# A change to a kernel

A Trainium2 kernel in raw Bass. Each change is traced through the code before it is run; then its result is given, and at the end why.

## The inputs

From the reference program:

~~~python
kernel_name = 'mk_decoder_preln_d1_seqx_r8_5bb291'
~~~

The reference program's inputs, by name, type and shape:

~~~text
x: float32 [8, 256, 128]
ctx_1024: float32 [8, 256, 128]
L0_attn_norm_w: float32 [128]
L0_attn_Wq: float32 [128, 1024]
L0_attn_Wkv: float32 [128, 2048]
L0_attn_Wout: float32 [1024, 128]
L0_attn_Wg: float32 [128, 16]
L0_ffn_Wg: float32 [128, 12]
L0_ffn_Wup: float32 [12, 128, 512]
L0_ffn_bup: float32 [12, 512]
L0_ffn_Wdown: float32 [12, 512, 128]
L0_ffn_bdown: float32 [12, 128]
~~~

## The kernel

This version passes the check below. Parts that the changes do not touch are left out, as marked.

~~~python
from contextlib import ExitStack
import numpy as np
import concourse.bass as bass
from concourse import mybir
F32 = mybir.dt.float32
F32R = mybir.dt.float32r
BF16 = mybir.dt.bfloat16
I32 = mybir.dt.int32
ALU = mybir.AluOpType
ACT = mybir.ActivationFunctionType
AX = mybir.AxisListType
P = 128
B, S, D = 8, 256, 128
T = S // P
# ... lines 15 to 22 left out
N = B * S
# ... lines 24 to 26 left out
EARLY = -(-((B - 2) * S * TOPK - E * (SLOTS - 1)) // SLOTS)
SMALL = E - 1
NEXT = -(-((B - 1) * S * TOPK - E * (SLOTS - 1)) // SLOTS)
LATE = -(-(UNITS - HALVES * NEXT - SMALL) // HALVES)
BIG = NEXT + LATE
PLAIN = NEXT
TILES = BIG + SMALL
DEPTH = 6
CAP = N + SLOTS
PAD = 2 * S + SLOTS
# ... lines 37 to 51 left out
def retention_tables():
    half = RD // 2
    base = (np.arange(0, RD, 2, dtype=np.float32) + np.float32(0.4 * RD)) / np.float32(1.4 * RD)
    pos = np.arange(S, dtype=np.float32)
# ... lines 56 to 59 left out
    decay = gamma.astype(np.float64)[None, :] ** np.arange(S)[:, None]
    sign = np.tile([-1.0, 1.0], half)
    out = []
    for s, g in ((scale, decay), (1.0 / scale, 1.0 / decay)):
        for f, w in ((np.cos(angle), np.ones(RD)), (np.sin(angle), sign)):
            t = np.repeat(f.astype(np.float64) * s, 2, axis=1) * w
            out.append((g[:, :, None] * t[:, None, :]).reshape(S, RH * RD))
# ... lines 67 to 70 left out
def decoder(nc, x, ctx, norm_w, wq, wkv, wout, wg, f_wg, f_wup, f_bup, f_wdown, f_bdown, tables, out):
    with ExitStack() as stack:
# ... lines 73 to 88 left out
        xT_hi = sb("xT_hi", [P, S], F32R)
        xT_lo = sb("xT_lo", [P, S], F32R)
        xN = sb("xN", [P, S])
        xN_hi = sb("xN_hi", [P, S], F32R)
        xN_lo = sb("xN_lo", [P, S], F32R)
        qk = sb("qk", [P, 2, S])
# ... lines 95 to 124 left out
        scaleT = sb("scaleT", [P, 2, S])
# ... lines 126 to 135 left out
        xn3T = sb("xn3T", [P, S])
# ... lines 137 to 185 left out
        parts = sb("parts", [P, 2, E])
# ... lines 187 to 212 left out
            def early(name, shape):
                return first.enter_context(nc.sbuf_tensor(name, shape, F32R))
            kv_hi, kv_lo = early("kv_hi", [P, T, 2, HALF]), early("kv_lo", [P, T, 2, HALF])
            wv_hi, wv_lo = early("wv_hi", [P, H * DH]), early("wv_lo", [P, H * DH])
            wqk_hi, wqk_lo = early("wqk_hi", [P, 2, H * DH]), early("wqk_lo", [P, 2, H * DH])
        hT = sb("hT", [P, 2, HC, SLOTS])
        y_in = sb("y_in", [P, TOPK * FOUT * D])
        y_sb = sb("y_sb", [P, DEPTH, HALVES, D])
        wup_hi = sb("wup_hi", [P, 2, HID], F32R)
        wup_lo = sb("wup_lo", [P, 2, HID], F32R)
        xgT_hi = sb("xgT_hi", [P, 2, SLOTS], F32R)
        xgT_lo = sb("xgT_lo", [P, 2, SLOTS], F32R)
        xg = sb("xg", [P, DEPTH, HALVES, ROW])
        xgT_full = sb("xgT_full", [P, 2, SLOTS])
        SPANS = [slice(c * FOUT, (c + 1) * FOUT) for c in range(NT // FOUT - 1)] + [slice(n, n + T) for n in range(NT - FOUT, NT, T)]
        flat = p_sb[:, :, :, :].rearrange("p a h k -> p (a h k)"), pT[:, :, :, :].rearrange("p a h k -> p (a h k)")
        HALF_Y = TOPK * T * D
        y3 = [a.rearrange("p (n k d) -> p n k d", k=TOPK, d=D) for a in (
            wkv_sb[:, 0:2 * HALF_Y], y_in[:, :], flat[0][:, 0:2 * HALF_Y], flat[1][:, 0:HALF_Y], flat[1][:, HALF_Y:2 * HALF_Y])]
        kv_last = wkv_sb[:, :].rearrange("p (t a n) -> p t a n", t=T, a=2)
        spare = sb("spare", [P, 1])
        spare_p = sb("spare_p", [P, 3 + T * TOPK])
        sc = stack.enter_context(nc.psum_tensor("sc", [P, 3, 512], F32))
        zb = bank("zb")
        tb = [bank("tb_a"), bank("tb_b")]
        ob = bank("ob")
        xb = bank("xb")
        ffn_up = [[sc[:, 0, :], sc[:, 2, :]], tb]
        ffn_T = sc[:, 1, :]
        def halves(n):
            return HALVES if n < BIG else 1
        def results_before(n):
            return 16 * sum(halves(m) for m in range(n % DEPTH, n, DEPTH))
        def plain(n):
            return n < PLAIN or n >= BIG
        def wup_full(n):
            return wq_sb[:, n % 2 * HID:(n % 2 + 1) * HID]
        def place_of(n):
            if n < EARLY:
                return first_plan, n
            if n < NEXT:
                return next_plan, n - EARLY
            return (plan, n - NEXT) if n < BIG else (small_plan, n - BIG)
        def state_bank(b, half):
            return ob if b == B - 1 and half else xb
        def ffn_out(n):
            return ob if n > 1 and n % 2 == 0 else zb
        FIRST, SECOND, REST = slice(0, P), slice(P, 2 * P), slice(2 * P, H * DH)
        LAST_CHAIN = 3
        def turned(b, s):
            return b == 0 and s < PAIRS - 1 or b == B - 1 and s > 1
        def rows_done(b, s, per):
            return at(b, per * (PAIRS // 2), per * (s // 2 - (2 if s % 2 else 3)))
        def score_bank(w, h):
            return 1 if h else 2 * w
        def score_place(w, h):
            return score_bank(w, h) - w
        ld_x, ld_xs, ld_wq, ld_wk, ld_wv, ld_wo, ld_n, ld_g, ld_tab, ld_bd, ld_ctx, ld_up, ld_dn, stored = (
            sem(n) for n in ("ld_x", "ld_xs", "ld_wq", "ld_wk", "ld_wv", "ld_wo", "ld_n", "ld_g", "ld_tab", "ld_bd", "ld_ctx", "ld_up", "ld_dn", "stored"))
        row_out, row_in = ([sem(f"{name}{w}") for w in range(2)] for name in ("row_out", "row_in"))
        ld_e = [sem(f"ld_e{u}") for u in range(DEPTH)]
        scattered = [sem(f"scattered{u}") for u in range(DEPTH)]
        dispatched, padded, ld_y = sem("dispatched"), sem("padded"), [sem(f"ld_y{c}") for c in range(len(SPANS))]
        consts = sem("consts")
        consts_v = sem("consts_v")
        tables_ready = sem("tables_ready")
        pe_bup, a_bup, a_wqk = sem("pe_bup"), sem("a_bup"), sem("a_wqk")
        stat1 = sem("stat1")
        pe_S, pe_T, pe_PV, pe_Z, pe_XT, pe_G, pe_V, pe_OUT, pe_RET, pe_XN, pe_LG = (
            sem(n) for n in ("pe_S", "pe_T", "pe_PV", "pe_Z", "pe_XT", "pe_G", "pe_V", "pe_OUT",
                             "pe_RET", "pe_XN", "pe_LG"))
        v_nm, v_split, v_xlo, v_rg, v_norm, v_V, v_x1, v_x2, v_xn2, v_ret, v_xc3, v_xn3, v_lg, v_dl, v_xrn, v_chain = (
            sem(n) for n in ("v_nm", "v_split", "v_xlo", "v_rg", "v_norm", "v_V", "v_x1", "v_x2", "v_xn2", "v_ret", "v_xc3", "v_xn3",
                             "v_lg", "v_dl", "v_xrn", "v_chain"))
        a_P, a_PA, a_qk, a_hi_wv, a_PT, a_V, a_xT, a_xN, a_ge, a_xn3T, a_el = (
            sem(n) for n in ("a_P", "a_PA", "a_qk", "a_hi_wv", "a_PT", "a_V", "a_xT", "a_xN", "a_ge", "a_xn3T", "a_el"))
        a_kv, v_kv = sem("a_kv"), sem("v_kv")
        v_mean2, a_log1, a_guess1 = sem("v_mean2"), sem("a_log1"), sem("a_guess1")
        v_var, a_log, a_guess = sem("v_var"), sem("a_log"), sem("a_guess")
        p_kv, p_q, p_sum, p_ret, p_pack, p_keep, p_chain = (
            sem(n) for n in ("p_kv", "p_q", "p_sum", "p_ret", "p_pack", "p_keep", "p_chain"))
        pe_CNT, v_hit, v_filled, v_slot, v_pad, v_first, v_next, v_plan, v_fin = (sem(n) for n in ("pe_CNT", "v_hit", "v_filled", "v_slot", "v_pad", "v_first", "v_next", "v_plan", "v_fin"))
        f_row = sem("f_row")
        f_T, f_hi, f_w, f_xg, f_up, f_gelu, f_dn, f_y, f_out = (
            sem(n) for n in ("f_T", "f_hi", "f_w", "f_xg", "f_up", "f_gelu", "f_dn", "f_y", "f_out"))
        xs = nc.dram_tensor("tokens_by_expert", (ROWS, ROW), F32, kind="Internal").ap()
        scale_rows = nc.dram_tensor("scale_rows", (2, FLIP, P), F32, kind="Internal").ap()
        ys = nc.dram_tensor("results_by_token", (TOPK * N, D), F32, kind="Internal").ap()
        def at(b, per, k):
            if isinstance(b, tuple):
                return b[0] * per + (b[1] * per + k)
            return b * per + k
# ... lines 305 to 320 left out
        def _(sp):
# ... lines 322 to 336 left out
            def scale_row(b, s):
# ... lines 338 to 343 left out
                for h in range(2):
                    row = scale_rows[w, h * T:(h + 1) * T, :].rearrange("(a t) i -> a (t i)", a=1)
                    sp.dma_start(scaleT[h * DH:(h + 1) * DH, w, :], row.broadcast_to([DH, S])).then_inc(row_in[w], 16)
# ... lines 347 to 380 left out
            for n in range(NEXT, TILES):
# ... lines 382 to 386 left out
            reached = [[sp.value_load(landed[0:1, group, u:u + 1], min_val=results_before(BIG + u),
                                      max_val=results_before(TILES + (u - TILES) % DEPTH)) for u in range(DEPTH)] for group in range(3)]
# ... lines 389 to 401 left out
            for u in range(DEPTH):
                sp.wait_ge(scattered[u], results_before(TILES + (u - TILES) % DEPTH))
        @block.gpsimd
        def _(pool):
# ... lines 406 to 481 left out
            def retained(b, t):
                for half in range(2):
                    pool.wait_ge(v_ret, at(b, 4, 2 * t + half + 1))
# ... lines 485 to 598 left out
            for n in range(2, TILES):
                scatter(n)
        @block.scalar
        def _(act):
# ... lines 603 to 606 left out
            def high_q(c):
                act.activation(wqk_hi[:, 0, c], wq_sb[:, c], ACT.Copy, scale=SCALE).then_inc(a_wqk, 1)
            def high_k(c):
                act.activation(wqk_hi[:, 1, c], wkv_sb[:, c], ACT.Copy).then_inc(a_wqk, 1)
# ... lines 611 to 620 left out
            def xT_out(b):
                act.wait_ge(pe_XT, at(b, 1, 1))
                act.activation(xN[:, :], zb[:, S:2 * S], ACT.Copy, scale=normw_sb[:, 0:1])
                act.activation(xN_hi[:, :], zb[:, S:2 * S], ACT.Copy, scale=normw_sb[:, 0:1]).then_inc(a_xN, 1)
            def next_x(b):
# ... lines 626 to 628 left out
                act.activation(xT_hi[:, :], xN_hi[:, :], ACT.Copy)
                act.activation(xT_lo[:, :], xN_lo[:, :], ACT.Copy).then_inc(a_xT, 1)
            def qk_out(b, s):
                act.wait_ge(pe_Z, at(b, PAIRS, s + 1))
                act.activation(qk[:, :, :].rearrange("p h j -> p (h j)"), zb[:, :], ACT.Copy).then_inc(a_qk, 1)
            def probs(b, s):
                act.wait_ge(v_nm, at(b, PAIRS, s + 1))
                w = s % 2
                for h in (1, 0):
                    k, n = score_bank(w, h), score_place(w, h)
                    act.activation(p_sb[:, w, h, 0:P], sc[:, k, S:S + P], ACT.Exp, bias=nmx[:, w, 0, n:n + 1],
                                   accum_out=total[:, w, 0, h:h + 1])
                    act.activation(p_sb[:, w, h, P:3 * P], sc[:, k, 0:S], ACT.Exp, bias=nmx[:, w, 1, n:n + 1],
                                   accum_out=total[:, w, 1, h:h + 1]).then_inc(a_PA if h else a_P, 1)
            def pT_out(b, s):
# ... lines 644 to 646 left out
                for h in range(2):
                    ins = act.activation(pT[:, s % 2, h, 0:n], tb[h][:, 0:n], ACT.Copy)
                ins.then_inc(a_PT, 1)
            def v_out(b, n, src, t, half):
                act.wait_ge(pe_V, at(b, 4, n))
                act.activation(v_sb[:, t, half * 8:half * 8 + 8, 0:DH], src[:, :].rearrange("p (h d) -> p h d", h=8), ACT.Copy).then_inc(a_V, 1)
            def kv_high(b, t):
                act.wait_ge(p_kv, at(b, T, t + 1))
                act.activation(kv_hi[:, t, :, :], kv[:, t, :, :], ACT.Copy).then_inc(a_kv, 1)
            def step(cur, prev, nxt, s):
# ... lines 657 to 665 left out
                elif cur is not None and nxt is not None:
                    qk_out(nxt, 0)
                if prev is not None and s == 7:
                    act.wait_ge(pe_XN, at(prev, 1, 1))
                    act.activation(xn3T[:, :], xb[:, 0:S], ACT.Copy).then_inc(a_xn3T, 1)
                if cur is not None:
                    if s == 7 and nxt is not None:
                        next_x(nxt)
                    if s == 0:
                        act.wait_ge(pe_G, at(cur, 1, 1))
                        act.activation(gexp[:, :, :].rearrange("p t h -> p (t h)"), xb[:, 32:32 + T * H], ACT.Exp, scale=-1.0).then_inc(a_ge, 1)
# ... lines 677 to 681 left out
                if (w := lagged(cur, prev, s, 1)) and (s != 1 if cur is not None else s < 1):
                    pT_out(*w)
                if cur is not None:
                    if s == 1:
                        v_out(cur, 2, xb, 0, 0)
                        v_out(cur, 4, tb[1], 1, 0)
                if prev is not None:
                    if s == 7:
                        act.wait_ge(v_dl, at(prev, 1, 1))
                        act.activation(el[:, :, :], dl[:, :, :], ACT.Exp).then_inc(a_el, 1)
            act.wait_ge(ld_wq, 16)
            high_q(FIRST)
            first_root(0, 0, T)
            act.wait_ge(ld_wk, 16)
            high_k(FIRST)
            act.wait_ge(ld_n, 16)
            xT_out(0)
            high_q(SECOND)
            high_k(SECOND)
            qk_out(0, 0)
            next_x(0)
            high_q(REST)
            high_k(REST)
            for s in range(PAIRS):
                if s == 4:
                    act.wait_ge(pe_bup, 1)
                    act.activation(bup_sb[:, :, :].rearrange("p e c -> p (e c)"), xb[:, 0:E * HC], ACT.Copy).then_inc(a_bup, 1)
                    act.wait_ge(consts, 6)
                    act.wait_ge(consts_v, 1)
                    act.activation(tri_r[:, :], tri[:, :], ACT.Copy)
                    act.activation(ones_r[:, :], ones[:, :], ACT.Copy)
                step(0, None, 1, s)
                if s == 0:
                    act.wait_ge(ld_wv, 16)
                    act.activation(wv_hi[:, :], wkv_sb[:, H * DH:], ACT.Copy).then_inc(a_hi_wv, 1)
                if s == 1:
                    first_root(1, T, 2 * T)
                if s == 6:
                    first_root(2, 2 * T, NT)
            with act.Fori(0, B - 2) as i:
                for s in range(PAIRS):
                    step((i, 1), (i, 0), (i, 2), s)
            for s in range(PAIRS):
                step(B - 1, B - 2, None, s)
            expert = {}
            def gelu(n):
                for j in range(2):
                    act.wait_ge(f_up, 2 * n + j + 1)
                    w = halves(n) * P
                    for m in range(2):
                        c = 2 * j + m
                        ins = act.activation(hT[:, n % 2, c, 0:w], ffn_up[n % 2][j][:, m * w:(m + 1) * w],
                                             ACT.Gelu, bias=bup_sb[:, bass.ds(expert[n], 1), c:c + 1].rearrange("p a c -> p (a c)"))
                    ins.then_inc(f_gelu, 1)
            def up_high(n):
                table, k = place_of(n)
                if n == BIG:
                    act.wait_ge(v_plan, 2)
                if n == 0:
                    act.wait_ge(v_first, 1)
                    act.wait_ge(ld_up, 16)
                if n == EARLY:
                    act.wait_ge(v_next, 1)
                if n == NEXT:
                    act.wait_ge(v_plan, 1)
                expert[n] = act.value_load(table[0:1, 1, k:k + 1], min_val=0, max_val=E - 1)
                if n < BIG:
                    act.activation(wup_full(n) if plain(n) else wup_hi[:, n % 2, :], wup_all[:, bass.ds(expert[n], 1), :].rearrange("p a n -> p (a n)"), ACT.Copy).then_inc(f_w, 1)
            def tokens_high(n):
                act.wait_ge(f_T, n + 1)
                to = xgT_full if plain(n) else xgT_hi
                act.activation(to[:, n % 2, 0:halves(n) * P], ffn_T[:, 0:halves(n) * P], ACT.Copy).then_inc(f_hi, 1)
            def tile(n):
                if n == 0:
                    up_high(1)
                    tokens_high(1)
                    root(B - 1, 0)
                    act.preload_act_table_set(GELUS)
                    gelu(0)
                    return
                if n + 1 < TILES:
                    up_high(n + 1)
                    tokens_high(n + 1)
                gelu(n)
            up_high(0)
            pT_out(B - 1, PAIRS - 1)
            tokens_high(0)
            for n in range(LAST_CHAIN):
                tile(n)
            up_high(LAST_CHAIN + 1)
            tokens_high(LAST_CHAIN + 1)
            act.preload_act_table_set(ROOTS)
            root(B - 1, 1)
            act.wait_ge(pe_XN, B)
            act.activation(xn3T[:, :], xb[:, 0:S], ACT.Copy).then_inc(a_xn3T, 1)
            act.wait_ge(v_dl, B)
            act.activation(el[:, :, :], dl[:, :, :], ACT.Exp).then_inc(a_el, 1)
            act.preload_act_table_set(GELUS)
            gelu(LAST_CHAIN)
            for n in range(LAST_CHAIN + 1, TILES):
                tile(n)
        @block.tensor
        def _(pe):
            pe.wait_ge(consts, 1)
            def x_T(b):
                pe.wait_ge(v_xrn, at(b, 1, 1))
                for t in range(T):
                    ins = pe.transpose(zb[:, S + t * P:S + (t + 1) * P], xrn[:, t, :], ident[:, :])
                ins.then_inc(pe_XT, 1)
            def split_product(o, lhs, rhs, last):
                for n, (l, m) in enumerate(((0, 0), (0, 1), (1, 0))):
                    ins = pe.matmul(o, lhs[l], rhs[m], start=(n == 0), stop=(last and n == 2), skip_group_check=True)
                return ins
            def qk_of(b, s, nxt):
                if s == 0:
                    pe.wait_ge(v_xlo, at(b, 1, 1))
                if s == 1:
                    pe.wait_ge(a_xT, at(b, 1, 1))
                if nxt is not None and s == 5:
                    pe.wait_ge(a_xN, at(nxt, 1, 1))
                if b == 0 and s < 3:
                    pe.wait_ge(v_split, 2 * (s + 1))
                wait(pe, a_qk, at(b, PAIRS, s))
                if s == 3:
                    pe.wait_ge(v_V, at(b, 2, 1))
                c = slice(s * P, (s + 1) * P)
                for n in range(2):
                    ins = split_product(zb[:, n * S:(n + 1) * S], (wqk_hi[:, n, c], wqk_lo[:, n, c]),
                                        (xT_hi[:, :], xT_lo[:, :]) if s else (xN_hi[:, :], xN_lo[:, :]), True)
                ins.then_inc(pe_Z, 1)
            def scores(b, s):
                w = s % 2
                wait(pe, a_P, at(b, PAIRS, s - 1))
                if b == 0 and s == 0:
                    pe.wait_ge(consts, 6)
                    pe.wait_ge(consts_v, 5)
                for n in range(2):
                    for h in range(2):
                        if h and n == 0:
                            wait(pe, a_PA, at(b, PAIRS, s))
                        r = slice(h * DH, (h + 1) * DH)
                        pe.matmul(sc[:, score_bank(w, h), P:P + S].rearrange("p (a j) -> p a j", a=2)[:, :, n * DH:(n + 1) * DH],
                                  pick16[r, n, :], mask16[r, n, :, :], start=(n == 0), stop=False, skip_group_check=True)
                pe.wait_ge(a_qk, at(b, PAIRS, s + 1))
                for t, o, n in ((1, 0, S), (0, S, P)):
# ... lines 827 to 845 left out
            def weigh(b, s):
# ... lines 847 to 851 left out
                for t in range(T):
                    for h in range(2):
                        ins = pe.matmul(ob[h * DH:(h + 1) * DH, t * P:S], v_sb[:, t, 2 * s + h, :],
                                        pT[:, s % 2, h, t * S:(2 + t) * P], start=(t == 0), stop=(t == 1), skip_group_check=True)
                ins.then_inc(pe_PV, 1)
            def expert_biases():
                pe.wait_ge(ld_wo, 48)
                pe.wait_ge(a_V, 1)
                pe.transpose(xb[:, 0:E * HC], bup_rows[:, :], ident[0:E * HC, 0:E * HC]).then_inc(pe_bup, 1)
            def gates(b, older):
                if older is not None:
                    pe.wait_ge(v_lg, at(older, 1, 1))
                else:
                    pe.wait_ge(ld_g, 16)
                for t in range(T):
                    ins = pe.matmul(xb[:, 32 + t * H:32 + (t + 1) * H], xN[:, t * P:(t + 1) * P], wg_sb[:, :], start=True, stop=True)
                ins.then_inc(pe_G, 1)
            def values(b, prev):
                if b == 0:
                    pe.wait_ge(v_split, 7)
                plan = ((zb, 1, 1), (xb, 0, 0), (tb[0], 0, 1), (tb[1], 1, 0))
                for n, (dst, t, half) in enumerate(plan):
                    if n == 0:
                        pe.wait_ge(a_qk, at(b, PAIRS, 3))
                    if n == 1:
                        pe.wait_ge(a_ge, at(b, 1, 1))
                        if prev is not None:
                            pe.wait_ge(v_filled, at(prev, 1, 1))
                    if n == 2:
                        pe.wait_ge(a_PT, at(b, PAIRS, 1))
                    c, k = slice(t * P, (t + 1) * P), slice(half * 512, half * 512 + 512)
                    split_product(dst[:, :], (xT_hi[:, c], xT_lo[:, c]), (wv_hi[:, k], wv_lo[:, k]), True).then_inc(pe_V, 1)
            def project(cur, b, pairs):
                pe.wait_ge(a_bup, 1)
                if cur is not None:
                    pe.wait_ge(a_V, at(cur, 2, 1))
                else:
                    pe.wait_ge(v_filled, at(b, 1, 1))
                pe.wait_ge(v_norm, at(b, PAIRS, PAIRS))
                for s in pairs:
                    for t in range(T):
                        ins = pe.matmul(xb[:, t * P:(t + 1) * P], oT[:, s, t, :], wout_sb[:, s, :],
                                        start=(t == 0 and s == 0), stop=(s == PAIRS - 1), skip_group_check=True)
                return ins
            def state(b, t, half):
                n = 2 * t + half
                o = state_bank(b, half)
                if n == 0:
                    pe.wait_ge(v_x1, at(b, 1, 1))
                elif b != B - 1:
                    pe.wait_ge(v_ret, at(b, 4, n))
                elif n > 1:
                    pe.wait_ge(v_ret, at(b, 4, n - 1))
                if b == B - 1:
                    if n == 0:
                        pe.wait_ge(p_kv, at(b, T, T))
                    if t:
                        pe.matmul(o[:, :], ones[:, :], kv_last[:, 0, half, :], start=True, stop=False)
                    pe.matmul(o[:, :], tri[:, :], kv_last[:, t, half, :], start=(t == 0), stop=True).then_inc(pe_RET, 1)
                    return
                if half == 0:
                    pe.wait_ge(v_kv, at(b, T, t + 1))
                parts = [(tri_r, m, t) for m in (kv_hi, kv_lo)] + [(ones_r, m, 0) for m in (kv_hi, kv_lo) if t]
                for j, (w, m, u) in enumerate(parts):
                    ins = pe.matmul(o[:, :], w[:, :], m[:, u, half, :], start=(j == 0), stop=(j == len(parts) - 1))
                ins.then_inc(pe_RET, 1)
            def ffn_in(b):
                pe.wait_ge(v_xc3, at(b, 1, 1))
                pe.wait_ge(v_ret, at(b, 4, 4))
                for t in range(T):
                    ins = pe.transpose(xb[:, t * P:(t + 1) * P], xc3[:, t, :], ident[:, :])
                ins.then_inc(pe_XN, 1)
            def logits(b):
                pe.wait_ge(a_xn3T, at(b, 1, 1))
                for t in range(T):
                    ins = pe.matmul(xb[:, t * E:(t + 1) * E], xn3T[:, t * P:(t + 1) * P], fwg_sb[:, :], start=True, stop=True)
                ins.then_inc(pe_LG, 1)
            def counts(cur, b):
                pe.wait_ge(v_hit, at(b, 1, 1))
                if cur is not None:
                    pe.wait_ge(a_ge, at(cur, 1, 1))
                o = [xb[:, 64 + n * E:64 + (n + 1) * E] for n in range(3)]
                pe.matmul(o[0], tri16[:, :], hit16[:, 0, :], start=True, stop=True)
                pe.matmul(o[1], ones16[:, :], hit16[:, 0, :], start=True, stop=False)
                pe.matmul(o[1], tri16[:, :], hit16[:, 1, :], start=False, stop=True)
                pe.matmul(o[2], ones16[:, :], hit16[:, 0, :], start=True, stop=False)
                pe.matmul(o[2], ones16[:, :], hit16[:, 1, :], start=False, stop=True).then_inc(pe_CNT, 1)
            def step(cur, prev, nxt, older, s):
                if cur is not None:
                    scores(cur, s)
                if prev is not None:
                    if s in (4, 5):
                        state(prev, s - 4, 0)
                if cur is not None and s + 1 < PAIRS:
                    qk_of(cur, s + 1, nxt)
                elif cur is not None and nxt is not None:
                    qk_of(nxt, 0, None)
                if cur is not None and s == 0:
                    gates(cur, older)
                if prev is not None and s == 7:
                    ffn_in(prev)
                if (w := lagged(cur, prev, s, 1)) and (cur is not None or s < 1):
                    turn(*w)
                if s == 3 and nxt is not None:
                    pe.wait_ge(a_qk, at(cur, PAIRS, s + 2))
                    x_T(nxt)
                if prev is not None and s == 2:
                    project(cur, prev, range(PAIRS)).then_inc(pe_OUT, 1)
                if prev is not None and s == 7:
                    logits(prev)
                if (w := lagged(cur, prev, s, 2)) and (cur is not None or s < 2):
                    weigh(*w)
                if cur is not None:
                    if s == 1:
                        values(cur, prev)
                if prev is None and s == 3:
                    expert_biases()
                if prev is not None:
                    if s in (4, 5):
                        state(prev, s - 4, 1)
                if older is not None:
                    counts(cur, older)
            def batch(cur, prev, nxt):
                for s in range(1, PAIRS):
                    step(cur, prev, nxt, None, s)
                step(nxt, cur, None, prev, 0)
            def keep_warm(products):
                for _ in range(products):
                    pe.transpose(tb[0][:, 0:P], ident[:, :], ident[:, :])
            keep_warm(28)
            x_T(0)
            keep_warm(8)
            qk_of(0, 0, None)
            step(0, None, 1, None, 0)
            batch(0, None, 1)
            with pe.Fori(0, B - 2) as i:
                batch((i, 1), (i, 0), (i, 2))
            for s in range(1, PAIRS):
                step(B - 1, B - 2, None, None, s)
            def turn_tokens(n):
                u = n % DEPTH
                pe.wait_ge(ld_e[u], (n // DEPTH + 1) * 16)
                if n and plain(n - 1):
                    pe.wait_ge(f_hi, n)
                elif n:
                    pe.wait_ge(f_xg, n - PLAIN)
                for a in range(halves(n)):
                    ins = pe.transpose(ffn_T[:, a * P:(a + 1) * P], xg[:, u, a, 0:D], ident[:, :])
                ins.then_inc(f_T, 1)
            def up(n):
                if n >= PLAIN:
                    pe.wait_ge(f_xg, n + 1 - PLAIN)
                else:
                    pe.wait_ge(f_w, n + 1)
                if plain(n):
                    pe.wait_ge(f_hi, n + 1)
                wait(pe, f_gelu, 2 * (n - 1))
                for k in range(HC):
                    c = slice(k * P, (k + 1) * P)
                    if plain(n):
                        w = halves(n) * P
                        ins = pe.matmul(ffn_up[n % 2][k // 2][:, (k % 2) * w:(k % 2 + 1) * w], wup_full(n)[:, c], xgT_full[:, n % 2, 0:w],
                                        start=True, stop=True, skip_group_check=True)
                        if k % 2:
                            ins.then_inc(f_up, 1)
# ... lines 1017 to 1022 left out
            def down(n):
                if n == 0:
                    pe.wait_ge(v_first, 1)
                    pe.wait_ge(ld_dn, E * 16)
                if n == EARLY:
                    pe.wait_ge(v_next, 1)
                if n == NEXT:
                    pe.wait_ge(v_plan, 1)
                if n == BIG:
                    pe.wait_ge(v_plan, 2)
                table, j = place_of(n)
                e = pe.value_load(table[0:1, 1, j:j + 1], min_val=0, max_val=E - 1)
                pe.wait_ge(f_gelu, 2 * (n + 1))
                wait(pe, f_y, n if n == 1 else n - 1)
                if n == 2:
                    pe.wait_ge(v_ret, B * 4)
                for k in range(HC):
                    for a in range(halves(n)):
                        ins = pe.matmul(ffn_out(n)[:, a * D:(a + 1) * D], hT[:, n % 2, k, a * P:(a + 1) * P],
                                        wdn_all[:, bass.ds(e, 1), k, :].rearrange("p a d -> p (a d)"),
                                        start=(k == 0 and a == 0), stop=(k == HC - 1), skip_group_check=True)
                ins.then_inc(f_dn, 1)
            b = B - 1
            turn(b, PAIRS - 1)
            weigh(b, PAIRS - 2)
            counts(None, b - 1)
            weigh(b, PAIRS - 1)
            turn_tokens(0)
            project(None, b, range(PAIRS)).then_inc(pe_OUT, 1)
            turn_tokens(1)
            up(0)
            state(b, 0, 0)
            state(b, 0, 1)
            turn_tokens(2)
            up(1)
            down(0)
            state(b, 1, 0)
            state(b, 1, 1)
            turn_tokens(3)
            up(2)
            down(1)
            up(3)
            turn_tokens(4)
            ffn_in(b)
            down(2)
            logits(b)
            up(4)
            counts(None, b)
            turn_tokens(5)
            down(3)
            for n in range(LAST_CHAIN + 2, TILES):
                if n + 1 < TILES:
                    turn_tokens(n + 1)
                up(n)
                down(n - 1)
            down(TILES - 1)
        @block.vector
        def _(dve):
            for k, shift in enumerate((INPUT_SHIFT, RESIDUAL_SHIFT)):
                dve.memset(unshift[:, k:k + 1], -0.5 * shift * float(np.log(2.0)))
            dve.memset(ones[:, :], 1.0).then_inc(consts_v, 1)
            dve.memset(scales[:, :], 0.0)
            dve.memset(base[:, E:E + 1], float(E * CAP))
            dve.memset(lg[:, :, E:LGW], NEG).then_inc(consts_v, 1)
            dve.memset(pick[:, :, TOPK:MAX8], NEG).then_inc(consts_v, 1)
            dve.memset(ones16[:, :], 1.0).then_inc(consts_v, 1)
            dve.wait_ge(consts, 4)
            dve.tensor_copy(pick16[DH:P, :, :], pick16[0:DH, :, :])
            dve.tensor_copy(mask16[DH:P, :, :, :], mask16[0:DH, :, :, :]).then_inc(consts_v, 1)
            def refine(link, out_, val, y, n):
                a, t = nwa[:, 0:n], nwt[:, 0:n]
                link(dve.scalar_tensor_tensor(a, y, -0.5, y, ALU.mult, ALU.mult))
                link(dve.scalar_tensor_tensor(t, a, 1.0, val, ALU.mult, ALU.mult))
                link(dve.scalar_tensor_tensor(out_, t, 1.5, y, ALU.add, ALU.mult))
            n1 = [0]
            def link1(ins):
                n1[0] += 1
                ins.then_inc(stat1, 1)
                dve.wait_ge(stat1, n1[0])
            def first_stats(a, z):
                for n in range(a, z):
                    ins = dve.bn_stats(st6[:, n, :], x_all[:, n, :])
                return ins
            def first_moments(a, z):
                for n in range(a, z):
                    ins = dve.bn_aggr(mv[:, n, :], st6[:, n, :])
                return ins
            def first_variance(k, a, z):
                dve.tensor_scalar(ms[:, a:z], mv[:, a:z, 1], 1.0 + RMS_EPS, LN_EPS * RMS_EPS, ALU.mult, ALU.add).then_inc(v_mean2, 1)
            def first_scale(k, a, z):
                dve.wait_ge(v_mean2, k + 1)
                dve.wait_ge(a_guess1, k + 1)
                refine(link1, rs1[:, a:z], ms[:, a:z], first_guess[:, a:z], z - a)
            dve.wait_ge(ld_x, 16)
            link1(first_stats(0, T))
# ... lines 1118 to 1137 left out
            def maxima(b, s):
                dve.wait_ge(pe_S, at(b, PAIRS, s + 1))
                w = s % 2
                dve.tensor_reduce(nmx[:, w, 0, :], sc[:, w:w + 2, S:S + P], AX.X, ALU.max, negate=True)
                dve.tensor_reduce(nmx[:, w, 1, :], sc[:, w:w + 2, 0:S], AX.X, ALU.max, negate=True).then_inc(v_nm, 1)
# ... lines 1143 to 1159 left out
            def scale_out(b, s):
# ... lines 1161 to 1166 left out
                dve.tensor_tensor(oT[:, s, :, :], ob[:, 0:S].rearrange("p (t i) -> p t i", t=T), by, ALU.mult).then_inc(v_norm, 1)
# ... lines 1168 to 1186 left out
            def first_residual(b, link):
                dve.wait_ge(pe_OUT, at(b, 1, 1))
                ins = dve.tensor_tensor(x1b[:, :, :], x_all[:, bass.ds(tile_of(b, 0), T), :],
                                        xb[:, 0:S].rearrange("p (t d) -> p t d", t=T), ALU.add)
# ... lines 1191 to 1196 left out
            def read_state(b, t, half):
# ... lines 1198 to 1204 left out
                dve.tensor_tensor(prod[:, half, :].rearrange("p (h e d) -> p h e d", h=8, e=RD),
                                  state_bank(b, half)[:, :].rearrange("p (h d e) -> p h e d", h=8, d=RD),
                                  bc(q, 2, RD), ALU.mult).then_inc(v_ret, 1)
# ... lines 1208 to 1220 left out
            def route_a(b, link):
                dve.wait_ge(pe_LG, at(b, 1, 1))
                dve.tensor_tensor(lg[:, :, 0:E], xb[:, 0:T * E].rearrange("p (t e) -> p t e", t=T),
# ... lines 1224 to 1237 left out
            def route_b(b, link):
                dve.wait_ge(pe_CNT, at(b, 1, 1))
                link(dve.tensor_tensor(place[:, :, :], xb[:, 64:64 + T * E].rearrange("p (t e) -> p t e", t=T),
                                       bc(filled[:, :], 1, T), ALU.add))
                dve.tensor_tensor(slot1[:, :, :], place[:, :, :], hit[:, :, :], ALU.mult)
                dve.tensor_tensor(filled[:, :], filled[:, :], xb[:, 64 + T * E:64 + 3 * E], ALU.add).then_inc(v_filled, 1)
# ... lines 1244 to 1261 left out
            def step(cur, prev, nxt, older, s, link):
# ... lines 1263 to 1292 left out
                if cur is not None and s == 1:
                    v_out(cur, 1, zb, 1, 1)
# ... lines 1295 to 1400 left out
            def later_plan(part, link):
                if part == 0:
# ... lines 1403 to 1405 left out
                    dve.tensor_tensor(parts[:, 1, :], filled[:, :], region[:, :], ALU.subtract)
# ... lines 1407 to 1423 left out
            def late_plan(part, link):
                if part == 0:
                    link(dve.scalar_tensor_tensor(count[:, :], filled[:, :], float(-P), region[:, :], ALU.add, ALU.subtract))
                    link(dve.tensor_tensor(more[:, :, :], bc(count[:, :], 2, M), bc(steps256[:, :], 1, E), ALU.is_gt))
                    link(dve.tensor_reduce(whole[:, :], more[:, :, :], AX.X, ALU.add))
                    link(dve.tensor_tensor(tiles_of[:, :], whole[:, :], used[:, :], ALU.subtract))
                if part == 1:
                    tile_ends(link, tiles_of[:, :])
                    first_rows(link, whole[:, :], SLOTS)
                if part == 2:
                    experts_past(link, LATE)
                    tile_rows(link, LATE, plan, SLOTS).then_inc(v_plan, 1)
# ... lines 1436 to 1456 left out
            def tiles_held(group, link):
                if group < 2:
                    link(dve.scalar_tensor_tensor(touched[:, :], used[:, :], float(-SLOTS), parts[:, group, :], ALU.mult, ALU.add))
# ... lines 1460 to 1467 left out
            def tokens(n):
# ... lines 1469 to 1485 left out
                elif n >= PLAIN:
# ... lines 1487 to 1495 left out
            def results(n):
                u = n % DEPTH
                if n == 0:
                    dve.wait_ge(ld_bd, 16)
                dve.wait_ge(f_dn, n + 1)
                h = halves(n)
                link(dve.tensor_tensor(y_sb[:, u, 0:h, :], ffn_out(n)[:, 0:h * D].rearrange("p (a d) -> p a d", a=h),
                                  bdn_sb[:, bass.ds(expert[n], 1), :].broadcast_to([P, h, D]), ALU.add))
                for a in range(h):
                    ins = dve.tensor_scalar(y_sb[:, u, a, :], y_sb[:, u, a, :], weight[:, u, a:a + 1], None, ALU.mult)
                ins.then_inc(f_y, 1)
            b = B - 1
            link = chain()
            for s in range(2, PAIRS):
                if s == 2:
                    dve.wait_ge(v_filled, B - 1)
                    dve.tensor_tensor(parts[:, 0, :], filled[:, :], region[:, :], ALU.subtract)
                    dve.tensor_copy(pad_row[:, :], filled[:, :]).then_inc(v_pad, 1)
                step(b, b - 1, None, None, s, link)
                if s in (2, 3, 4, 5):
                    early_plan(s - 2, link)
            for s in range(2):
                step(None, b, None, b - 1, s, link)
            early_plan(4, link)
            later_plan(0, link)
            first_residual(b, link)
            tokens(1)
            deviation(b, 0, link)
            read_state(b, 0, 0)
            read_state(b, 0, 1)
            tokens(2)
            results(0)
            later_plan(1, link)
            for half in range(2):
                read_state(b, 1, half)
                dve.wait_ge(v_ret, at(b, 4, half + 3))
                add_state(1, half, link)
                if half == 0:
                    later_plan(2, link)
            second_residual(b, link)
            tokens(3)
            results(1)
            deviation(b, 1, link)
            route_a(b, link)
            choose(link)
            scale_third()
            route_b(b, link)
            route_c(b, link)
            later_plan(3, link)
            tokens(4)
            results(2)
            late_plan(0, link)
            for n in range(LAST_CHAIN + 1, TILES):
                if n + 1 < TILES:
                    tokens(n + 1)
                if n in (LAST_CHAIN + 1, LAST_CHAIN + 2):
                    late_plan(n - LAST_CHAIN, link)
                if EARLY <= n < EARLY + 9:
                    late_small_plan(n - EARLY, link)
                results(n - 1)
            results(TILES - 1)
            fin = [0]
            def linkp(ins):
                fin[0] += 1
                ins.then_inc(v_fin, 1)
                dve.wait_ge(v_fin, fin[0])
            dve.wait_ge(p_keep, B)
            for c, n in enumerate(SPANS):
                dve.wait_ge(ld_y[c], 16)
                for k in range(TOPK):
                    ins = dve.tensor_tensor(x_all[:, n, :], x_all[:, n, :], y3[c][:, :, k, :], ALU.add)
                    if k < TOPK - 1:
                        linkp(ins)
                ins.then_inc(f_out, 1)
_INS = ['x', 'ctx_1024', 'L0_attn_norm_w', 'L0_attn_Wq', 'L0_attn_Wkv', 'L0_attn_Wout', 'L0_attn_Wg', 'L0_ffn_Wg',
        'L0_ffn_Wup', 'L0_ffn_bup', 'L0_ffn_Wdown', 'L0_ffn_bdown']
def kernel(**inputs):
    import concourse.bacc as bacc
    from concourse.bass_utils import run_bass_kernel_spmd
    nc = bacc.Bacc("TRN2", target_bir_lowering=False, num_devices=1)
    arrays, args = {}, []
    for name in _INS:
        arrays[f"in_{name}"] = np.ascontiguousarray(inputs[name])
    arrays["in_tables"] = retention_tables()
    for name, a in arrays.items():
        args.append(nc.dram_tensor(name, a.shape, mybir.dt.from_np(a.dtype), kind="ExternalInput").ap())
    args.append(nc.dram_tensor("out_0", (B, S, D), F32, kind="ExternalOutput").ap())
    decoder(nc, *args)
    r = run_bass_kernel_spmd(nc, [arrays], core_ids=[0])
    return r.results[0]["out_0"]
~~~

## The check

Each version is built for the chip and then run in the instruction-level simulator with its race detector on. The run must end, and the outputs must be finite and agree with the reference within bounds. A version can fail by a data race, a semaphore race, a deadlock, NaN or inf, wrong values, a read of memory that it has not written, or a refusal by the build. The simulator fills memory that was never written with NaN and refuses most reads of bytes that still belong to an earlier tile.

## Change 1, to the kernel above

~~~diff
--- before.py
+++ after.py
@@ -254,7 +254,9 @@
                 return next_plan, n - EARLY
             return (plan, n - NEXT) if n < BIG else (small_plan, n - BIG)
         def state_bank(b, half):
-            return ob if b == B - 1 and half else xb
+            if not half:
+                return xb
+            return ob if b == B - 1 else zb
         def ffn_out(n):
             return ob if n > 1 and n % 2 == 0 else zb
         FIRST, SECOND, REST = slice(0, P), slice(P, 2 * P), slice(2 * P, H * DH)
@@ -898,8 +900,6 @@
                 o = state_bank(b, half)
                 if n == 0:
                     pe.wait_ge(v_x1, at(b, 1, 1))
-                elif b != B - 1:
-                    pe.wait_ge(v_ret, at(b, 4, n))
                 elif n > 1:
                     pe.wait_ge(v_ret, at(b, 4, n - 1))
                 if b == B - 1:
@@ -942,6 +942,7 @@
                 if prev is not None:
                     if s in (4, 5):
                         state(prev, s - 4, 0)
+                        state(prev, s - 4, 1)
                 if cur is not None and s + 1 < PAIRS:
                     qk_of(cur, s + 1, nxt)
                 elif cur is not None and nxt is not None:
@@ -966,9 +967,6 @@
                         values(cur, prev)
                 if prev is None and s == 3:
                     expert_biases()
-                if prev is not None:
-                    if s in (4, 5):
-                        state(prev, s - 4, 1)
                 if older is not None:
                     counts(cur, older)
             def batch(cur, prev, nxt):
~~~

### Trace

1. The diff, hunk by hunk.
   - `state_bank`: half 0 stays in `xb`; half 1 of every batch before B-1 moves from `xb` to `zb`; batch B-1 keeps `ob`.
   - `state`: the wait on `v_ret` at count n, for `b != B - 1`, goes; every batch now takes `elif n > 1` with count n-1.
   - `step`, upper part: `state(prev, s - 4, 1)` now follows half 0 at s = 4 and 5, before `qk_of`.
   - `step`, lower part: the old call after `values`/`expert_biases` goes.
   Buffers: PSUM banks `xb`, `zb`. Semaphores: `v_ret`, `pe_RET`.

2. Is the `xb` side still safe? At n = 2, `state` writes `xb` after `v_ret` reaches at(b, 4, 1), which is `read_state(b, 0, 0)` done. That was the only reader of half 0 for t = 0, because half 1 is elsewhere. n = 3 waits for 2, which is the read of (0, 1) from `zb`. `ffn_in` waits for at(b, 4, 4) before using `xb`. This side closes by those counts.

3. Do the reader and writer agree on the bank? `read_state` takes `state_bank(b, half)[:, :]`, so DVE also reads `zb` for half 1, and `b` as a loop tuple compares unequal to B-1. The matmul output is `o[:, :]`, 512 fp32 columns, one bank; `zb` is used as 2*S = 512 columns. Shape and operands hold. The pair counts of `pe_RET` are unchanged: four increments per batch in order n = 0..3.

4. Who else uses `zb`? `qk_of` writes all of it, `qk_out` on ScalarE reads all of it, `x_T` writes `zb[:, S + t * P:...]`, `xT_out` reads `zb[:, S:2 * S]`, and `values` uses it for plan entry 0.

5. First loop trip, i = 0: cur = 1, prev = 0, nxt = 2, taking 8 pairs a batch. At s = 3 the PE runs `qk_of(1, 4)`, waits for `a_qk` at(1, 8, 5) = 13, then `x_T(2)` transposes into `zb[:, 256:512]`. ScalarE then copies that range twice in `xT_out(2)`, and the second copy increments `a_xN`.

6. Step s = 4: `scores(1, 4)` waits for `a_qk` 13, already met. `state(0, 0, 0)` waits for `v_x1` 1 and `v_kv` 1, writing `xb`. `state(0, 0, 1)` has n = 1: neither `n == 0` nor `n > 1`, half is not 0, so there is no wait at all. It writes all 512 columns of `zb`. Is `xT_out(2)` finished by then? The wait for that is `pe.wait_ge(a_xN, at(nxt, 1, 1))` in `qk_of` with s == 5, which comes after this state on the queue. `v_x1` and `v_kv` concern batch 0, and no printed line ties them to this ScalarE read. So the overwrite of the transposed tokens appears unordered, though part of those chains is left out.

7. What follows the state? `qk_of(1, 5)` runs next. Its waits: `a_xN` for nxt, and `a_qk` at(1, 8, 5) = 13, met before. Neither is `v_ret`. Its first matmul has `start=True` into `zb[:, 0:256]`. DVE's `read_state(0, 0, 1)` can begin only after that state's `pe_RET`, and its end is announced by `v_ret` = 2. Could `a_xN` carry that order? `xT_out(2)` needs only `pe_XT`, issued at s = 3, before the state existed; its ScalarE neighbours cannot be shown to wait for `v_ret`. So nothing printed holds the PE write behind the VectorE read.

8. Middle point, s = 5: `state(0, 1, 0)` waits for `v_ret` 1, `state(0, 1, 1)` waits for 2. Then `qk_of(1, 6)` waits for `a_qk` at(1, 8, 6) = 14, already required by `scores(1, 5)`. It has no `a_xN` test. `read_state(0, 1, 1)` raises `v_ret` to 4, which the PE first requires at s = 7 in `ffn_in`. The race repeats with no candidate wait left.

9. Last trip, cur = 7, prev = 6: nxt is None, so the `x_T` hazard vanishes, but `qk_of(7, 5)` and `qk_of(7, 6)` overwrite `zb` as in step 8. Batch 7's own half 1 is in `ob` with count n-1 as before.

10. Is it also a bank conflict? The Trainium skill's PSUM page says a TensorE write and a VectorE access to one bank and quadrant at the same time are an error that the hardware does not arbitrate. The matmul writes and DVE reads here share all four quadrants of `zb`.

11. Is there a cycle? Waits were only removed or lowered; no new PE wait needs a later PE result. No deadlock is found.

12. Weighing: the unordered pair of step 8 exists in every batch with a predecessor. Corrupted values could follow, but the race detector should meet the unordered accesses first. The forecast is a data race on `zb`.

Verdict before the run: it fails with a data race (chance of passing: 3 in 100).

### Result

The version failed with a data race.

~~~text
PsumBankConflict: PSUM bank conflict (core 0): PE WRITE(zb) and the earlier Activation READ(zb) both use PSUM bank 3, partitions 0-31, and nothing orders them: the earlier instruction is Activation instruction #118 and engine PE is only synchronized with Activation instructions through #114.
Prior Instruction I-2136 : ACT Activation out=[dt.float32r@xN_hi_set:[[256, 128], [1, 256]]] in=[dt.float32@zb_set+256:[[512, 128], [1, 256]], 0, dt.float32@normw_sb_set:[[1, 128], [1, 1]], 0] func=ActivationFunctionType.Copy  update:S[a_xN]++1
Current Instruction I-4514 :  PE Matmult out=[dt.float32@zb_set:[[512, 128], [1, 512]]] in=[dt.float32r@kv_hi_set+512:[[2048, 128], [1, 512]], dt.float32r@tri_r_set:[[128, 128], [1, 128]]] start_tensor_calc=True stop_tensor_calc=False tile_size=(128, 128) tile_position=(0, 0) 
~~~

## Trying a fix

Step 6 names it: the PE write at `kv_hi_set+512` is `state(prev, 0, 1)`, and the Activation read of `zb_set+256` into `xN_hi` is #118, while PE knows only #114. Steps 7 and 8 name the twin fault, `qk_of` over the unread state; both need a wait.

~~~diff
--- before.py
+++ after.py
@@ -943,7 +943,11 @@
                     if s in (4, 5):
                         state(prev, s - 4, 0)
+                        if s == 4 and nxt is not None:
+                            pe.wait_ge(a_xN, at(nxt, 1, 1))
                         state(prev, s - 4, 1)
+                late = cur is not None and prev is not None and s in (4, 5)
                 if cur is not None and s + 1 < PAIRS:
-                    qk_of(cur, s + 1, nxt)
+                    if not late:
+                        qk_of(cur, s + 1, nxt)
                 elif cur is not None and nxt is not None:
                     qk_of(nxt, 0, None)
@@ -966,4 +970,7 @@
                     if s == 1:
                         values(cur, prev)
+                if late:
+                    pe.wait_ge(v_ret, at(prev, 4, 2 * (s - 4) + 2))
+                    qk_of(cur, s + 1, nxt)
                 if prev is None and s == 3:
                     expert_biases()
~~~

The `a_xN` wait orders the ScalarE copies before half 1 enters `zb`; the `v_ret` counts 2 and 4 order its VectorE read before `qk_of`. Placing `qk_of` after `turn` and `weigh` lets VectorE meet its wait on `weigh` first. The risk is a deadlock: the left-out VectorE step may read half 1 only after the next `maxima`, which needs the delayed `qk_of`. That order cannot be seen, so confidence stays moderate. Chance of passing: 60 in 100.

The patched version passed the check.

The run confirms that the two waits hold together and end without deadlock; on a chip the patched version was not run. It cures the fault and keeps both halves ahead of `qk_of`. It gives up the early `qk_of` at s = 4 and 5. That move, meant to let VectorE meet its waits, rests on a guess at left-out lines; neither it nor either wait was tested alone.

## Why change 1 failed

The deciding rule is in the message: two engines use one PSUM bank and quadrant, and nothing orders them; the Trainium skill's PSUM page adds that the hardware does not arbitrate two engines on one bank and quadrant at the same time. In the passing kernel half 1 went to `xb`, so the next PE write to `zb` after `x_T` was `qk_of`, behind its own `a_xN` wait. The change puts the half 1 matmul of `state(prev, 0, 1)` into `zb` ahead of that wait. On a chip an overlap gives an error and wrong reads, and an early write loses the tokens; not run.

The trace in hindsight. The forecast was right, and step 6 decided it: it names the `xT_out` read, the unguarded n = 1 matmul and the later `a_xN` wait. Step 4's list of `zb` users omits `ffn_out(n)`, through which `down` writes that bank and `results` reads it. Recounted, `a_qk` 13 and 14 and the `v_ret` counts 1, 2 and 4 hold.

Step 12 names only "the unordered pair of step 8"; the reported pair is step 6's, and its matmul precedes `qk_of(1, 5)` on the PE queue. Step 9 calls cur = 7, prev = 6 the last trip, but the loop's last trip has cur = 6, prev = 5 and nxt = 7; s = 4 and 5 of the pair 7 and 6 run in the steps after the loop. Step 6 hedged on left-out chains; the message settles that doubt.

The overwrite of `zb` before `read_state` follows from printed PE waits in step 8; in step 7 it also rests on left-out ScalarE and VectorE lines, since `a_xN` could carry an order. No run showed it alone: the first stopped at step 6's pair, and the patched version waits for `v_ret` before both `qk_of` calls.

To carry over. When an accumulator moves to another PSUM bank, or its matmul is issued earlier, list that bank's last accesses on other engines and check that a wait, direct or through a chain, orders each before the matmul, and does not stand only in a later call. Then check that the bank's next writer is ordered after the accumulator's own reader.
